# A change to a kernel

A Trainium2 kernel in Tile for eight cores. Each change is traced through the code before it is run; then its result is given, and at the end why.

## The inputs

From the reference program:

~~~python
kernel_name = 'mk_decoder_postln_d1_seqx_r4_14c534'
~~~

The reference program's inputs, by name, type and shape, before any split over the cores:

~~~text
x: bfloat16 [4, 512, 256]
ctx_1024: bfloat16 [4, 512, 256]
L0_attn_Wq: bfloat16 [256, 128]
L0_attn_Wk: bfloat16 [256, 128]
L0_attn_Wg1: bfloat16 [256, 16]
L0_attn_Wg2: bfloat16 [16, 128]
L0_attn_Wv: bfloat16 [256, 256]
L0_attn_Wg: bfloat16 [256, 256]
L0_attn_bg: bfloat16 [256]
L0_attn_Wo: bfloat16 [256, 256]
L0_xattn_W_q: bfloat16 [256, 256]
L0_xattn_W_k: bfloat16 [256, 256]
L0_xattn_W_v: bfloat16 [256, 256]
L0_xattn_W_o: bfloat16 [256, 256]
L0_xattn_b_o: bfloat16 [256]
L0_ffn_W_r: bfloat16 [256, 256]
L0_ffn_W_k: bfloat16 [256, 256]
L0_ffn_W_v: bfloat16 [256, 256]
L0_ffn_mu_r: bfloat16 [256]
L0_ffn_mu_k: bfloat16 [256]
~~~

## The kernel

This version passes the check below.

~~~python
import numpy as np
import concourse.bass as bass
import concourse.tile as tile
from concourse import mybir
from concourse.libnrt import PhysicalAddress, get_dma_mask_from_physical, logical_to_physical_core_id
BF = mybir.dt.bfloat16
F32 = mybir.dt.float32
ACTF = mybir.ActivationFunctionType
ALU = mybir.AluOpType
AX = mybir.AxisListType
GROUPS = [list(range(8))]
def input_shard_spec():
    b = (("core_a", "core_b"), None, None)
    return {"x": b, "ctx_1024": b}
def _consts():
    p = np.arange(128)
    ident = np.eye(128)
    ones = np.ones((128, 128))
    ones128 = np.full((128, 128), 1.0 / 128.0)
    later = (p[:, None] > p[None, :]).astype(np.float64)
    ind = (p[:, None] // 8 == np.arange(16)[None, :]).astype(np.float64)
    bd = (p[:, None] // 8 == np.arange(256)[None, :] // 16).astype(np.float64)
    return np.concatenate([ident, ones, ones128, later, ind, bd], axis=1)
def _np_bf16(a):
    import ml_dtypes
    return np.ascontiguousarray(a).astype(ml_dtypes.bfloat16)
def kernel(tc: tile.TileContext, ins: dict, outs: list) -> None:
    nc = tc.nc
    out = outs[0]
    cst_d = nc.inline_tensor(_np_bf16(_consts()), name="cst_tab")
    qm = (np.arange(128)[:, None] // 16 == np.arange(8)[None, :]).astype(np.float64)
    qmask_d = nc.inline_tensor(_np_bf16(np.repeat(qm[:, :, None], 128, axis=2)), name="qmask_tab")
    core = np.zeros((8, 128, 1))
    core[1::2] = 1.0
    core_d = nc.inline_tensor(core.astype(np.float32), name="core_tab")
    from contextlib import ExitStack
    V, A, G = nc.vector, nc.scalar, nc.gpsimd
    mm = nc.tensor.matmul
    with ExitStack() as es:
        sb = es.enter_context(tc.sbuf_pool(name="sb", bufs=1))
        ps2 = es.enter_context(tc.psum_pool(name="ps2", bufs=2))
        ps = es.enter_context(tc.psum_pool(name="ps", bufs=3))
        psa = es.enter_context(tc.psum_pool(name="psa", bufs=1))
        def S(shape, dt, name):
            return sb.tile(shape, dt, name=name)
        def P2(shape, name, dt=F32):
            return ps2.tile(shape, dt, name=name, tag="big")
        def P1(shape, name, dt=F32):
            return ps.tile(shape, dt, name=name, tag="one")
        def PA(shape, name, dt=F32):
            return psa.tile(shape, dt, name=name, tag="av")
        es.enter_context(tc.manual_schedule())
        todo = []
        def at(t, fn, *a):
            todo.append((t, len(todo), fn, a))
        epsc = S([128, 1], F32, "epsc")
        eps8 = S([128, 1], F32, "eps8")
        c40 = S([128, 1], F32, "c40")
        mhalf = S([128, 1], F32, "mhalf")
        G.memset(mhalf[:], -0.5)
        zero = S([128, 128], BF, "zero")
        wg1 = S([128, 2, 128], BF, "wg1")
        wg2 = S([128, 128], BF, "wg2")
        recv = S([128, 2], BF, "recv")
        every = [S([128, 8, 256], BF, f"every{T}") for T in range(2)]
        V.memset(wg1[:], 0.0)
        V.memset(wg2[:], 0.0)
        V.memset(epsc[:], 1e-5)
        V.memset(eps8[:], 8e-5)
        V.memset(c40[:], 40.0)
        V.memset(zero[:], 0.0)
        V.memset(recv[:], 0.0)
        rows = S([1, 8, 256], BF, "rows")
        x_d, c_d = ins["x"], ins["ctx_1024"]
        cst = S([128, 784], BF, "cst")
        xo = S([128, 2, 256], BF, "xo")
        xp = S([128, 2, 256], BF, "xp")
        ctx = S([128, 4, 256], BF, "ctx")
        flag = S([128, 1], F32, "flag")
        def wload(eng, name, cols, key):
            t = S([128, 2, cols], BF, name)
            eng.dma_start(out=t[:], in_=ins[key][:, :].rearrange("(n p) c -> p n c", p=128))
            return t
        def bload(eng, name, key):
            t = S([128, 256], BF, name)
            eng.dma_start(out=t[:], in_=ins[key][None, :].to_broadcast((128, 256)))
            return t
        wv = wload(nc.scalar, "wv", 256, "L0_attn_Wv")
        nc.scalar.dma_start(out=cst[:, 0:128], in_=cst_d[:, 0:128])
        nc.scalar.dma_start(out=wg1[:, :, 0:16], in_=ins["L0_attn_Wg1"][:, :].rearrange("(n p) c -> p n c", p=128))
        nc.scalar.dma_start(out=wg2[0:16, :], in_=ins["L0_attn_Wg2"][:, :])
        nc.scalar.preload_act_table_set("natural_log_exp_and_others")
        pid = nc.sync.partition_id()
        half = pid % 2
        nc.sync.dma_start(out=xo[:], in_=x_d[0, bass.ds(half * 256, 256), :].rearrange("(n p) c -> p n c", p=128))
        nc.sync.dma_start(out=xp[:], in_=x_d[0, 0:256, :].rearrange("(n p) c -> p n c", p=128))
        wk = wload(nc.sync, "wk", 128, "L0_attn_Wk")
        wq = wload(nc.sync, "wq", 128, "L0_attn_Wq")
        nc.sync.dma_start(out=flag[:], in_=core_d[bass.ds(pid, 1), :, :].rearrange("a p c -> p (a c)"))
        wg = wload(nc.sync, "wg", 256, "L0_attn_Wg")
        bg = bload(nc.sync, "bg", "L0_attn_bg")
        nc.sync.dma_start(out=ctx[:], in_=c_d[0].rearrange("(n p) c -> p n c", p=128))
        xwk = wload(nc.sync, "xwk", 256, "L0_xattn_W_k")
        xwv = wload(nc.sync, "xwv", 256, "L0_xattn_W_v")
        wo = wload(nc.sync, "wo", 256, "L0_attn_Wo")
        xwq = wload(nc.sync, "xwq", 256, "L0_xattn_W_q")
        bo = bload(nc.sync, "bo", "L0_xattn_b_o")
        xwo = wload(nc.sync, "xwo", 256, "L0_xattn_W_o")
        fwr = wload(nc.sync, "fwr", 256, "L0_ffn_W_r")
        fwk = wload(nc.sync, "fwk", 256, "L0_ffn_W_k")
        fwv = wload(nc.sync, "fwv", 256, "L0_ffn_W_v")
        mu = S([128, 2, 2], BF, "mu")
        qmask = S([128, 8, 128], BF, "qmask")
        nc.gpsimd.dma_start(out=cst[:, 128:784], in_=cst_d[:, 128:784])
        with nc.allow_non_contiguous_dma(reason="256 two-byte values each"):
            nc.gpsimd.dma_start(out=mu[:, 0, :], in_=ins["L0_ffn_mu_r"].rearrange("(n p) -> p n", p=128))
            nc.gpsimd.dma_start(out=mu[:, 1, :], in_=ins["L0_ffn_mu_k"].rearrange("(n p) -> p n", p=128))
        nc.gpsimd.dma_start(out=qmask[:], in_=qmask_d[:, :, :])
        ident = cst[:, 0:128]
        ones = cst[:, 128:256]
        ones128 = cst[:, 256:384]
        later = cst[:, 384:512]
        ind = cst[:, 512:528]
        bdm = cst[:, 528:784]
        va = S([128, 4, 16, 17], BF, "va")
        G.memset(va[:, :, :, 16:17], 1.0)
        def transpose(dst, src):
            nc.tensor.transpose(dst, src, ident)
        psum = {}
        def tsl(T):
            return slice(T * 128, (T + 1) * 128)
        def transposes(src, j, name):
            pt = psum[name] = P1([128, 2, 256], name, BF)
            for i in range(2):
                for c in range(2):
                    transpose(pt[:, c, i * 128 : (i + 1) * 128], src[:, j + i, c * 128 : (c + 1) * 128])
        wvc = S([128, 2, 256], BF, "wvc")
        wvm = S([128, 32], F32, "wvm")
        wvr = S([128, 2, 16, 16, 8], BF, "wvr")
        def head_means():
            V.tensor_reduce(wvm[:], wv[:].rearrange("p c (h v) -> p (c h) v", v=16), AX.X, ALU.add)
            V.tensor_scalar(wvm[:], wvm[:], 1.0 / 16.0, None, ALU.mult)
        def centre(c):
            V.tensor_tensor(
                wvc[:, c, :].rearrange("p (h v) -> p h v", v=16),
                wv[:, c, :].rearrange("p (h v) -> p h v", v=16),
                wvm[:, 16 * c : 16 * c + 16].unsqueeze(2).to_broadcast((128, 16, 16)),
                ALU.subtract,
            )
        def replicate(eng, c, b):
            eng.tensor_copy(
                out=wvr[:, c, 8 * b : 8 * b + 8],
                in_=wvc[:, c, :].rearrange("p (h v) -> p v h", v=16)[:, 8 * b : 8 * b + 8, :].unsqueeze(3).to_broadcast((128, 8, 16, 8)),
            )
        wg1T = S([128, 256], BF, "wg1T")
        wgg = S([128, 2, 128], BF, "wgg")
        def g1t():
            p = psum["g1"] = P1([128, 256], "g1p", BF)
            for c in range(2):
                transpose(p[:, c * 128 : (c + 1) * 128], wg1[:, c, :])
        def g12():
            p = psum["g12"] = P1([128, 2, 128], "ggp")
            for c in range(2):
                mm(p[:, c, :], lhsT=wg1T[:, c * 128 : (c + 1) * 128], rhs=wg2[:], start=True, stop=True)
        xoT = S([128, 2, 256], BF, "xoT")
        xpT = S([128, 2, 256], BF, "xpT")
        qkT = S([128, 2, 256], BF, "qkT")
        ga = S([128, 2, 128], F32, "ga")
        lown = S([128, 2, 128], F32, "lown")
        g = S([128, 2, 128], F32, "g")
        gz = S([128, 8, 128], F32, "gz")
        def lanes(name, w_, T):
            p = psum[name, T] = P1([128, 128], name)
            for c in range(2):
                mm(p[:], lhsT=w_[:, c, :], rhs=xoT[:, c, tsl(T)], start=c == 0, stop=c == 1)
        def lcopy(name, i, T):
            A.copy(out=qkT[:, i, tsl(T)], in_=psum[name, T][:])
        def gates_a(T):
            A.activation(ga[:, T, :], psum["kg", T][:], ACTF.Abs)
        def gates_a2(T):
            A.activation(ga[:, T, :], ga[:, T, :], ACTF.Exp, scale=-1.0)
        def gates_b(T):
            A.activation(ga[:, T, :], ga[:, T, :], ACTF.Ln, bias=1.0)
        def gates_c(T):
            V.scalar_tensor_tensor(lown[:, T, :], psum["kg", T][:], 0.0, ga[:, T, :], ALU.min, ALU.subtract)
        def gates_d(T):
            A.activation(g[:, T, :], lown[:, T, :], ACTF.Exp, scale=1.0 / 16.0)
        def gates_rep():
            G.memset(gz[:, :, 0:1], 0.0)
            G.tensor_copy(out=gz[:, :, 1:128], in_=g[:, 1, 1:128].unsqueeze(1).to_broadcast((128, 8, 127)))
        vrs = S([128, 2, 2, 8, 128], BF, "vrs")
        u = S([128, 2, 2, 8, 128], BF, "u")
        st = S([128, 2, 2, 8, 128], BF, "st")
        w = S([128, 2, 2, 8, 128], BF, "w")
        def values(name, T, b, j0=0, n=8):
            vr = psum[name] = P2([128, n, 128], name)
            for j in range(n):
                for c in range(2):
                    mm(vr[:, j, :], lhsT=wvr[:, c, 8 * b + j0 + j].rearrange("p h k -> p (h k)"), rhs=xoT[:, c, tsl(T)], start=c == 0, stop=c == 1)
        def vcopy(name, T, b):
            A.copy(out=vrs[:, T, b], in_=psum[name][:])
        def umul(eng, T, b, j0=0, n=8, name=None):
            src = psum[name][:] if name else vrs[:, T, b, j0 : j0 + n]
            eng.tensor_tensor(u[:, T, b, j0 : j0 + n], src, qkT[:, 0, tsl(T)].unsqueeze(1).to_broadcast((128, n, 128)), ALU.mult)
        def wmul(eng, T, b, j0=0, n=8):
            eng.tensor_tensor(w[:, T, b, j0 : j0 + n], st[:, T, b, j0 : j0 + n], qkT[:, 1, tsl(T)].unsqueeze(1).to_broadcast((128, n, 128)), ALU.mult)
        def scan(T, b, j, n=1):
            V.tensor_tensor_scan(
                st[:, T, b, j : j + n, :].rearrange("p j f -> p (j f)"),
                g[:, T, :] if n == 1 else gz[:, 0:n, :].rearrange("p j f -> p (j f)"),
                u[:, T, b, j : j + n, :].rearrange("p j f -> p (j f)"),
                0.0,
                ALU.mult,
                ALU.add,
            )
        at(2.6, head_means)
        at(3.5, centre, 0)
        at(3.5, g1t)
        at(3.9, lambda: V.tensor_copy(out=wg1T[:], in_=psum["g1"][:]))
        at(4.0, replicate, G, 0, 0)
        at(4.1, centre, 1)
        at(4.3, g12)
        at(4.45, replicate, V, 1, 0)
        at(4.5, transposes, xo, 0, "xoTp")
        at(5.0, lambda: V.tensor_copy(out=wgg[:], in_=psum["g12"][:]))
        at(5.0, replicate, G, 0, 1)
        at(5.1, transposes, xp, 0, "xpTp")
        at(5.15, lambda: A.copy(out=xoT[:, :, 128:256], in_=psum["xoTp"][:, :, 128:256]))
        at(5.4, lambda: V.tensor_copy(out=xoT[:, :, 0:128], in_=psum["xoTp"][:, :, 0:128]))
        at(5.45, lambda: V.tensor_copy(out=xpT[:], in_=psum["xpTp"][:]))
        at(5.6, lanes, "kg", wgg, 1)
        at(5.7, lanes, "k", wk, 1)
        at(5.8, replicate, V, 1, 1)
        at(5.85, values, "vr10a", 1, 0, 0, 4)
        at(5.9, gates_a, 1)
        at(5.9, gates_a2, 1)
        at(6.4, lcopy, "k", 0, 1)
        at(6.5, gates_b, 1)
        at(6.9, gates_c, 1)
        at(7.0, umul, V, 1, 0, 0, 4, "vr10a")
        at(7.1, gates_d, 1)
        at(7.3, values, "vr10b", 1, 0, 4, 4)
        at(7.5, gates_rep)
        at(7.8, scan, 1, 0, 0)
        at(7.8, scan, 1, 0, 1)
        at(7.8, scan, 1, 0, 2)
        at(7.8, scan, 1, 0, 3)
        at(8.9, umul, V, 1, 0, 4, 4, "vr10b")
        at(9.7, scan, 1, 0, 4)
        at(9.7, scan, 1, 0, 5)
        at(9.7, scan, 1, 0, 6)
        at(9.7, scan, 1, 0, 7)
        at(8.2, values, "vr11", 1, 1)
        at(9.1, vcopy, "vr11", 1, 1)
        at(10.0, lanes, "q", wq, 1)
        at(10.6, lcopy, "q", 1, 1)
        at(10.4, umul, G, 1, 1, 4, 4)
        at(11.5, umul, G, 1, 1, 0, 4)
        at(12.8, wmul, G, 1, 0)
        at(14.9, scan, 1, 1, 0, 4)
        at(12.4, scan, 1, 1, 4, 4)
        at(16.0, wmul, V, 1, 1)
        tm = [(1, 0), (1, 1), (0, 0)]
        gt = S([128, 3, 128], F32, "gt")
        ltok = S([128, 3, 128], BF, "ltok")
        vt = S([128, 3, 256], BF, "vt")
        er = S([128, 3, 128], F32, "er")
        kt = S([128, 3, 128], BF, "kt")
        dec = S([128, 2, 128], F32, "dec")
        qd = S([128, 3, 128], BF, "qd")
        bds = S([128, 2, 256], BF, "bds")
        def tokens(name, w_, pool):
            p = psum[name] = pool([128, 3, 128], name)
            for i, (a, n) in enumerate(tm):
                for c in range(2):
                    mm(p[:, i, :], lhsT=(xoT, xpT)[a][:, c, tsl(n)], rhs=w_[:, c, :], start=c == 0, stop=c == 1)
        def tvalues(i):
            a, n = tm[i]
            p = psum["vp%d" % i] = P1([128, 256], "vp")
            for c in range(2):
                mm(p[:], lhsT=(xoT, xpT)[a][:, c, tsl(n)], rhs=wvc[:, c, :], start=c == 0, stop=c == 1)
        def tvcopy(i):
            p = psum["vp%d" % i]
            if tm[i][0]:
                A.activation(vt[:, i, :], p[:], ACTF.Copy, scale=flag[:])
            else:
                A.copy(out=vt[:, i, :], in_=p[:])
        def tgates_a():
            A.activation(gt[:], psum["kt"][:], ACTF.Abs)
        def tgates_a2():
            A.activation(gt[:], gt[:], ACTF.Exp, scale=-1.0)
        def tgates_a3():
            A.activation(gt[:], gt[:], ACTF.Ln, bias=1.0)
        def tgates_b():
            V.scalar_tensor_tensor(ltok[:], psum["kt"][:], 0.0, gt[:], ALU.min, ALU.subtract)
        def suffix():
            rp = psum["rp"] = P1([128, 3, 128], "rp")
            mm(rp[:, 0, :], lhsT=later, rhs=ltok[:, 0, :], start=True, stop=False)
            mm(rp[:, 0, :], lhsT=ones, rhs=ltok[:, 1, :], start=False, stop=True)
            mm(rp[:, 1, :], lhsT=later, rhs=ltok[:, 1, :], start=True, stop=True)
            mm(rp[:, 2, :], lhsT=later, rhs=ltok[:, 2, :], start=True, stop=True)
        def states():
            stp = psum["st"] = P1([128, 2, 256], "stp")
            mm(stp[:, 0, :], lhsT=kt[:, 0, :], rhs=vt[:, 0, :], start=True, stop=False)
            mm(stp[:, 0, :], lhsT=kt[:, 1, :], rhs=vt[:, 1, :], start=False, stop=True)
            mm(stp[:, 1, :], lhsT=kt[:, 2, :], rhs=vt[:, 2, :], start=True, stop=True)
        def decay(T):
            V.tensor_tensor_scan(dec[:, T, :], g[:, T, :], zero[:], 1.0, ALU.mult, ALU.add)
        def qdecay(T):
            G.tensor_tensor(qd[:, T, :], dec[:, T, :], qkT[:, 1, tsl(T)], ALU.mult)
        at(6.9, tokens, "kt", wgg, P1)
        at(7.6, tgates_a)
        at(7.6, tgates_a2)
        at(7.6, tgates_a3)
        at(8.85, tgates_b)
        at(9.2, suffix)
        at(9.6, tokens, "kp", wk, PA)
        at(10.2, lambda: A.activation(er[:], psum["rp"][:], ACTF.Exp, scale=1.0 / 16.0))
        for i in range(3):
            at(10.3 + i * 0.3, tvalues, i)
            at(10.8 + i * 0.4, tvcopy, i)
        at(12.0, lambda: V.tensor_tensor(kt[:], psum["kp"][:], er[:], ALU.mult))
        at(12.2, states)
        at(13.5, lambda: V.tensor_tensor(bds[:], psum["st"][:], bdm.unsqueeze(1).to_broadcast((128, 2, 256)), ALU.mult))
        at(11.3, lanes, "kg", wgg, 0)
        at(11.4, lanes, "k", wk, 0)
        at(11.5, lanes, "q", wq, 0)
        at(11.9, gates_a, 0)
        at(11.9, gates_a2, 0)
        at(12.3, gates_b, 0)
        at(12.35, lcopy, "k", 0, 0)
        at(12.36, lcopy, "q", 1, 0)
        at(12.7, gates_c, 0)
        at(12.8, gates_d, 0)
        at(14.0, decay, 1)
        at(14.1, decay, 0)
        at(14.2, qdecay, 1)
        at(14.25, qdecay, 0)
        at(15.85, lambda: A.activation(qd[:, 2, :], qd[:, 1, :], ACTF.Copy, scale=dec[:, 0, 127:128]))
        at(12.3, values, "vr00", 0, 0)
        at(15.0, vcopy, "vr00", 0, 0)
        at(13.5, values, "vr01", 0, 1)
        at(17.3, vcopy, "vr01", 0, 1)
        at(16.0, umul, G, 0, 0, 0, 4)
        at(17.95, umul, G, 0, 0, 4, 4)
        at(19.0, umul, G, 0, 1, 0, 4)
        at(20.35, umul, G, 0, 1, 4, 4)
        ez = S([128, 2, 256], F32, "ez")
        zc = S([128, 2, 256], F32, "zc")
        gate = S([128, 2, 256], F32, "gate")
        def gate_mm(T):
            zp = psum["z%d" % T] = P1([128, 256], "zp")
            for c in range(2):
                mm(zp[:], lhsT=xoT[:, c, tsl(T)], rhs=wg[:, c, :], start=c == 0, stop=False)
            mm(zp[:], lhsT=ones128, rhs=bg[:], start=False, stop=True)
        def gate_a(T):
            A.activation(zc[:, T, :], psum["z%d" % T][:], ACTF.Relu, bias=c40[:])
        def gate_a2(T):
            A.activation(ez[:, T, :], zc[:, T, :], ACTF.Exp, scale=-1.0, bias=c40[:])
        def gate_b(T):
            A.activation(ez[:, T, :], ez[:, T, :], ACTF.Ln, bias=1.0)
        def gate_b2(T):
            A.activation(ez[:, T, :], ez[:, T, :], ACTF.Exp, scale=-1.0)
        def gate_out(T):
            V.scalar_tensor_tensor(gate[:, T, :], zc[:, T, :], 40.0, ez[:, T, :], ALU.subtract, ALU.mult)
        at(12.2, gate_mm, 1)
        at(12.9, gate_a, 1)
        at(12.9, gate_a2, 1)
        at(16.15, gate_b, 1)
        at(16.15, gate_b2, 1)
        at(16.8, gate_out, 1)
        at(21.6, gate_mm, 0)
        at(22.9, gate_a, 0)
        at(22.9, gate_a2, 0)
        at(24.0, gate_b, 0)
        at(24.0, gate_b2, 0)
        at(25.8, gate_out, 0)
        x2 = S([128, 2, 256], BF, "x2")
        x2T = S([128, 2, 260], BF, "x2T")
        x1s = S([128, 2, 256], BF, "x1s")
        qbds = S([128, 2, 2, 8, 128], BF, "qbds")
        mvs, rss, st6s = {}, {}, {}
        POW = ("t0l1", "t1l2")
        def ln_stats(yp, name, n=128):
            st6 = S([n, 6], F32, name + "6")
            mvs[name] = S([n, 2], F32, name + "mv")
            st6s[name] = st6
            V.bn_stats(out=st6[:], in_=yp)
        def ln_aggr(name):
            V.bn_aggr(out=mvs[name][:], in_=st6s[name][:])
            if name in POW:
                V.tensor_scalar(mvs[name][:, 1:2], mvs[name][:, 1:2], 1e-5, None, ALU.add)
        def ln_rs(name):
            n = mvs[name].shape[0]
            rs = rss[name] = S([n, 1], F32, name + "rs")
            if name in POW:
                G.tensor_tensor(rs[:], mvs[name][:, 1:2], mhalf[0:n], ALU.pow)
                return
            A.activation(rs[:], mvs[name][:, 1:2], ACTF.Ln, bias=epsc[0:n])
        def ln_rs2(name):
            if name not in POW:
                A.activation(rss[name][:], rss[name][:], ACTF.Exp, scale=-0.5)
        def ln_out(yp, name, dst):
            V.tensor_scalar(dst, yp, mvs[name][:, 0:1], rss[name][:], ALU.subtract, ALU.mult)
        def transpose_tile(src, name):
            pt = psum[name] = P1([128, 2, 128], name, BF)
            for c in range(2):
                transpose(pt[:, c, :], src[:, c * 128 : (c + 1) * 128])
        sqs = S([128, 2, 256], F32, "sqs")
        ss = S([128, 2, 16], F32, "ss")
        ogs = S([128, 2, 256], F32, "ogs")
        ogn = S([128, 2, 256], BF, "ogn")
        ogT = S([128, 2, 2, 128], BF, "ogT")
        x1T = S([128, 2, 2, 128], BF, "x1T")
        qs = S([128, 2, 2, 128], BF, "qs")
        def o_mm(T):
            op = psum["o%d" % T] = P1([128, 256], "op")
            opv = op[:].rearrange("p (h v) -> p h v", v=16)
            mm(op[:], lhsT=qd[:, T, :], rhs=bds[:, T, :], start=True, stop=False, skip_group_check=True)
            if T == 1:
                mm(op[:], lhsT=qd[:, 2, :], rhs=bds[:, 0, :], start=False, stop=False, skip_group_check=True)
            for b in range(2):
                for j in range(8):
                    mm(opv[:, :, 8 * b + j], lhsT=w[:, T, b, j, :], rhs=ind, start=False, stop=True, skip_group_check=True)
        def o_sq(T):
            op = psum["o%d" % T]
            A.activation(sqs[:, T, :], op[:], ACTF.Square)
        def o_sum(T):
            V.tensor_reduce(ss[:, T, :], sqs[:, T, :].rearrange("p (h v) -> p h v", v=16), AX.X, ALU.add)
        def o_gate(T):
            V.tensor_tensor(ogs[:, T, :], psum["o%d" % T][:], gate[:, T, :], ALU.mult)
        def o_rs(T):
            A.activation(ss[:, T, :], ss[:, T, :], ACTF.Ln, scale=1.0 / 16.0, bias=eps8[:])
        def o_rs2(T):
            A.activation(ss[:, T, :], ss[:, T, :], ACTF.Exp, scale=-0.5)
        def o_norm(T):
            V.tensor_tensor(
                ogn[:, T, :].rearrange("p (h v) -> p h v", v=16),
                ogs[:, T, :].rearrange("p (h v) -> p h v", v=16),
                ss[:, T, :].unsqueeze(2).to_broadcast((128, 16, 16)),
                ALU.mult,
            )
        def y1_mm(T):
            yp = psum["y1%d" % T] = P1([128, 256], "y1")
            mm(yp[:], lhsT=ident, rhs=xo[:, T, :], start=True, stop=False)
            for c in range(2):
                mm(yp[:], lhsT=ogT[:, T, c, :], rhs=wo[:, c, :], start=False, stop=c == 1)
        def q_mm(T):
            qp = psum["q%d" % T] = P1([128, 2, 128], "qp")
            for d in range(2):
                for c in range(2):
                    mm(qp[:, d, :], lhsT=xwq[:, c, d * 128 : (d + 1) * 128], rhs=x1T[:, T, c, :], start=c == 0, stop=c == 1)
        def q_bd(T, d):
            V.tensor_tensor(qbds[:, T, d], qmask[:], qs[:, T, d, :].unsqueeze(1).to_broadcast((128, 8, 128)), ALU.mult)
        def evac(copy, dst, name):
            copy(out=dst, in_=psum[name][:])
        def y1_stats(T):
            ln_stats(psum["y1%d" % T][:], "t%dl1" % T)
        def y2_stats(T):
            ln_stats(psum["y2%d" % T][:], "t%dl2" % T)
        def y1_aggr(T):
            ln_aggr("t%dl1" % T)
        def y2_aggr(T):
            ln_aggr("t%dl2" % T)
        also = {o_sum: o_gate, o_rs: o_rs2, y1_stats: y1_aggr, y2_stats: y2_aggr, ln_rs: ln_rs2}
        def tail(T, copy, times):
            n = "t%d" % T
            steps = [
                (o_mm, T),
                (o_sq, T),
                (o_sum, T),
                (o_rs, T),
                (o_norm, T),
                (transpose_tile, ogn[:, T, :], n + "og"),
                (evac, copy, ogT[:, T], n + "og"),
                (y1_mm, T),
                (y1_stats, T),
                (ln_rs, n + "l1"),
                (lambda: ln_out(psum["y1%d" % T][:], n + "l1", x1s[:, T, :]),),
                (transpose_tile, x1s[:, T, :], n + "x1"),
                (evac, copy, x1T[:, T], n + "x1"),
                (q_mm, T),
                (evac, copy, qs[:, T], "q%d" % T),
                (q_bd, T, 0),
                (q_bd, T, 1),
            ]
            assert len(steps) == len(times)
            for t, (fn, *a) in zip(times, steps):
                at(t, fn, *a)
                if fn in also:
                    at(t, also[fn], *a)
        tail(1, A.copy, [16.7, 17.0, 17.3, 17.65, 18.0, 18.4, 18.7, 19.0, 19.6, 20.1, 20.4, 21.0, 21.3, 21.6, 22.0, 22.3, 22.9])
        at(17.7, scan, 0, 0, 0)
        at(18.4, scan, 0, 0, 1)
        at(18.4, scan, 0, 0, 2)
        at(18.4, scan, 0, 0, 3)
        at(18.4, scan, 0, 0, 4)
        at(20.1, scan, 0, 0, 5)
        at(20.9, scan, 0, 0, 6)
        at(20.9, scan, 0, 0, 7)
        at(21.5, scan, 0, 1, 0)
        at(21.5, scan, 0, 1, 1)
        at(21.5, wmul, G, 0, 0)
        at(23.5, scan, 0, 1, 2)
        at(23.5, scan, 0, 1, 3)
        at(23.5, scan, 0, 1, 4)
        at(23.5, scan, 0, 1, 5)
        at(23.5, scan, 0, 1, 6)
        at(23.5, scan, 0, 1, 7)
        at(25.6, wmul, V, 0, 1)
        def warm_tile():
            psum["warm"] = PA([128, 512], "warm")
        def warm():
            if "warm" not in psum:
                warm_tile()
            mm(psum["warm"][:], lhsT=ident, rhs=wvr[:, 0, 0:4].rearrange("p a h k -> p (a h k)"), start=True, stop=True, skip_group_check=True)
        for t in (17.1, 17.2, 18.45, 18.5, 19.15, 19.3, 19.35, 21.1, 21.15, 21.4, 21.9, 22.0, 22.05, 22.1):
            at(t, warm)
        ctxT = S([128, 2, 512], BF, "ctxT")
        kcT = S([128, 2, 512], BF, "kcT")
        def kc_mm(d):
            p = psum["kc%d" % d] = P1([128, 512], "kcp")
            for c in range(2):
                mm(p[:], lhsT=xwk[:, c, d * 128 : (d + 1) * 128], rhs=ctxT[:, c, :], start=c == 0, stop=c == 1)
        def vc_mm(k):
            p = psum["vc%d" % k] = P1([128, 256], "vcp")
            for c in range(2):
                mm(p[:], lhsT=ctxT[:, c, k * 128 : (k + 1) * 128], rhs=xwv[:, c, :], start=c == 0, stop=c == 1)
        def vc_copy(k):
            A.copy(out=va[:, k, :, 0:16], in_=psum["vc%d" % k][:].rearrange("p (h v) -> p h v", v=16))
        for i, j in enumerate((0, 2)):
            at(14.6 + i * 0.1, transposes, ctx, j, "ctxTp%d" % i)
            at((18.2, 18.95)[i], lambda j=j, i=i: A.copy(out=ctxT[:, :, j * 128 : (j + 2) * 128], in_=psum["ctxTp%d" % i][:]))
        for d in range(2):
            at((19.45, 20.15)[d], kc_mm, d)
            at((20.1, 20.6)[d], lambda d=d: A.copy(out=kcT[:, d, :], in_=psum["kc%d" % d][:]))
        for k in range(4):
            at((20.8, 21.7, 22.1, 22.5)[k], vc_mm, k)
            at((21.5, 22.3, 22.55, 22.8)[k], vc_copy, k)
        muf = S([128, 2, 2], F32, "muf")
        omu = S([128, 2, 2], F32, "omu")
        wmix = S([128, 2, 2, 2, 256], BF, "wmix")
        wvT = S([128, 2, 256], BF, "wvT")
        fT = S([128, 2, 2, 256], BF, "fT")
        def mu_prep():
            G.tensor_copy(out=muf[:], in_=mu[:])
            G.tensor_scalar(omu[:], muf[:], -1.0, 1.0, ALU.mult, ALU.add)
        def f_tr(i, wf):
            pt = psum["f%d" % i] = P1([128, 2, 256], "fwt", BF)
            for d in range(2):
                for c in range(2):
                    transpose(pt[:, c, d * 128 : (d + 1) * 128], wf[:, d, c * 128 : (c + 1) * 128])
        def f_scale(i, j):
            for c in range(2):
                V.tensor_scalar(wmix[:, i, j, c, :], fT[:, i, c, :], (muf, omu)[j][:, i, c : c + 1], None, ALU.mult)
        at(24.0, mu_prep)
        for i, wf in ((0, fwr), (1, fwk), (2, fwv)):
            t = (35.6, 36.4, 40.0)[i]
            at(t, f_tr, i, wf)
            at(t + 0.3, evac, V.tensor_copy, fT[:, i] if i < 2 else wvT[:], "f%d" % i)
            if i < 2:
                at(t + 0.7, f_scale, i, 0)
                at(t + 0.7, f_scale, i, 1)
        units = [(T, d, k) for T in (1, 0) for d in range(2) for k in range(4)]
        pts = {}
        def scores(n):
            T, d, k = units[n]
            scp = psum["s%d" % n] = P2([128, 8, 128], "scp")
            for hh in range(2):
                mm(scp[:, 4 * hh : 4 * hh + 4, :], lhsT=kcT[:, d, k * 128 : (k + 1) * 128], rhs=qbds[:, T, d, 4 * hh : 4 * hh + 4, :], start=True, stop=True)
        def expo(n):
            pts[n] = sb.tile([128, 8, 128], BF, name="pt", tag="pt", bufs=6)
            A.activation(pts[n][:], psum["s%d" % n][:], ACTF.Exp, scale=0.25)
        def av(n):
            T, d, k = units[n]
            if d + k == 0:
                psum["av%d" % T] = PA([128, 16, 17], "av")
            for h in range(8):
                mm(psum["av%d" % T][:, 8 * d + h, :], lhsT=pts[n][:, h, :], rhs=va[:, k, 8 * d + h, :], start=d + k + h == 0, stop=k == 3, skip_group_check=True)
        E1, E0 = 23.9, 33.0
        for n in range(16):
            t = E1 + 0.95 * n if n < 8 else E0 + 0.95 * (n - 8)
            at(t, expo, n)
            at(t - (1.2 if n < 2 else 0.9), scores, n)
            at(t + 0.95 if n < 8 else max(t + 0.95, 36.7 + 0.01 * n), av, n)
        tail(0, V.tensor_copy, [26.4, 26.65, 26.9, 27.6, 27.9, 28.3, 28.5, 28.7, 29.1, 29.6, 29.9, 30.4, 30.6, 30.9, 31.2, 31.5, 32.1])
        mbd = S([128, 2, 8, 16], BF, "mbd")
        pq = S([128, 2, 512], BF, "pq")
        nmax = S([128, 1], BF, "nmax")
        safe_f = S([1, 1], F32, "safe_f")
        safe = S([1, 1], mybir.dt.int32, "safe")
        reg = {}
        def m_mm():
            p = psum["m"] = P1([128, 2, 8, 16], "mq")
            for d in range(2):
                for c in range(2):
                    blk = xwq[:, c, d * 128 : (d + 1) * 128]
                    mm(p[:, d].rearrange("p h v -> p (h v)"), lhsT=blk, rhs=blk, start=c == 0, stop=c == 1)
        def m_mask():
            V.tensor_tensor(mbd[:], psum["m"][:], qmask[:, :, 0:16].unsqueeze(1).to_broadcast((128, 2, 8, 16)), ALU.mult)
        def kn_mm(d):
            p = psum["kn%d" % d] = P1([128, 512], "kn")
            mm(p[:], lhsT=mbd[:, d].rearrange("p h v -> p (h v)"), rhs=kcT[:, d, :], start=True, stop=True)
        def kn_mul(d):
            V.tensor_tensor(pq[:, d, :], psum["kn%d" % d][:], kcT[:, d, :], ALU.mult)
        def kn_sum():
            p = psum["n2"] = P1([128, 4, 2, 8], "n2")
            for k in range(4):
                for d in range(2):
                    mm(p[:, k, d, :], lhsT=pq[:, d, k * 128 : (k + 1) * 128], rhs=qmask[:, :, 0], start=True, stop=True)
        def kn_max():
            V.tensor_reduce(nmax[:], psum["n2"][:].rearrange("p k d h -> p (k d h)"), AX.X, ALU.max)
        def kn_t():
            p = psum["nt"] = P1([1, 128], "nt")
            mm(p[:], lhsT=nmax[:], rhs=ident, start=True, stop=True)
        def kn_cmp():
            V.tensor_reduce(safe_f[:], psum["nt"][:], AX.X, ALU.max)
        def kn_cmp2():
            V.tensor_scalar(safe[:], safe_f[:], 324.0, None, ALU.is_le)
        ENG = (mybir.EngineType.PE, mybir.EngineType.Activation, mybir.EngineType.DVE)
        def kn_load():
            reg["safe"] = nc.values_load(safe[0:1, 0:1], engines=ENG, min_val=0, max_val=1, skip_runtime_bounds_check_because="a comparison's result")
        at(27.4, m_mm)
        at(28.05, m_mask)
        at(32.0, kn_mm, 0)
        at(32.7, kn_mul, 0)
        at(32.9, kn_mm, 1)
        at(33.4, kn_mul, 1)
        at(34.0, kn_sum)
        at(34.3, kn_max)
        at(34.6, kn_t)
        at(34.8, kn_cmp)
        at(34.8, kn_cmp2)
        at(35.2, kn_load)
        negm = S([128, 128], BF, "negm")
        negmT = S([128, 128], BF, "negmT")
        mrow = S([128, 16], F32, "mrow")
        mbk = S([128, 2, 8, 128], BF, "mbk")
        def exact(T):
            pool = P1 if T else P2
            for d in range(2):
                for h in range(8):
                    p = pool([128, 512], "qk")
                    mm(p[:], lhsT=qbds[:, T, d, h, :], rhs=kcT[:, d, :], start=True, stop=True)
                    V.tensor_reduce(mrow[:, 8 * d + h : 8 * d + h + 1], p[:], AX.X, ALU.max)
            V.memset(negm[:], 0.0)
            V.tensor_scalar(negm[:, 0:16], mrow[:], -1.0, None, ALU.mult)
            p = pool([128, 128], "nm", BF)
            transpose(p[:], negm[:])
            V.tensor_copy(out=negmT[:], in_=p[:])
            for d in range(2):
                V.tensor_tensor(
                    mbk[:, d],
                    negmT[:].unsqueeze(1).to_broadcast((128, 8, 128)),
                    ident[:, 8 * d : 8 * d + 8].unsqueeze(2).to_broadcast((128, 8, 128)),
                    ALU.mult,
                )
            for d in range(2):
                for k in range(4):
                    for hh in range(2):
                        p = pool([128, 4, 128], "sx")
                        mm(p[:], lhsT=kcT[:, d, k * 128 : (k + 1) * 128], rhs=qbds[:, T, d, 4 * hh : 4 * hh + 4, :], start=True, stop=False)
                        mm(p[:], lhsT=ones, rhs=mbk[:, d, 4 * hh : 4 * hh + 4, :], start=False, stop=True)
                        pt = sb.tile([128, 4, 128], BF, name="px", tag="px", bufs=2)
                        A.activation(pt[:], p[:], ACTF.Exp, scale=0.25)
                        for h in range(4):
                            hd = 8 * d + 4 * hh + h
                            mm(psum["av%d" % T][:, hd, :], lhsT=pt[:, h, :], rhs=va[:, k, hd, :], start=d + k + hh + h == 0, stop=k == 3, skip_group_check=True)
        def guard(T):
            with tc.If(reg["safe"] == 0, preferred_fallthrough_block=False):
                exact(T)
        at(36.2, guard, 1)
        at(E0 + 0.95 * 8 + 0.25, guard, 0)
        at_ = S([128, 2, 256], BF, "at")
        atT = S([128, 2, 2, 128], BF, "atT")
        rc = S([128, 2, 16], F32, "rc")
        def a_norm(T):
            avp = psum["av%d" % T]
            V.reciprocal(rc[:, T, :], avp[:, :, 16])
            V.tensor_tensor(at_[:, T, :].rearrange("p (h v) -> p h v", v=16), avp[:, :, 0:16], rc[:, T, :].unsqueeze(2).to_broadcast((128, 16, 16)), ALU.mult)
        def y2_a(T):
            y2 = psum["y2%d" % T] = P1([128, 256], "y2")
            mm(y2[:], lhsT=ident, rhs=x1s[:, T, :], start=True, stop=False)
            mm(y2[:], lhsT=ones128, rhs=bo[:], start=False, stop=False)
        def y2_b(T):
            for c in range(2):
                mm(psum["y2%d" % T][:], lhsT=atT[:, T, c, :], rhs=xwo[:, c, :], start=False, stop=c == 1)
        def finish(T, times):
            n = "t%d" % T
            steps = [
                (a_norm, T),
                (transpose_tile, at_[:, T, :], n + "at"),
                (evac, V.tensor_copy, atT[:, T], n + "at"),
                (y2_a, T),
                (y2_b, T),
                (y2_stats, T),
                (ln_rs, n + "l2"),
                (lambda: ln_out(psum["y2%d" % T][:], n + "l2", x2[:, T, :]),),
                (transpose_tile, x2[:, T, :], n + "x2"),
                (evac, V.tensor_copy, x2T[:, :, 1 + T * 128 : 129 + T * 128], n + "x2"),
            ]
            assert len(steps) == len(times)
            for t, (fn, *a) in zip(times, steps):
                at(t, fn, *a)
                if fn in also:
                    at(t, also[fn], *a)
        finish(1, [36.3, 37.0, 37.3, 37.4, 37.7, 38.2, 38.7, 39.0, 39.6, 39.8])
        E = E0 + 0.95 * 8
        finish(0, [E + 0.5, E + 1.2, E + 1.5, E - 0.4, E + 1.7, E + 2.3, E + 3.0, E + 3.4, E + 4.0, E + 4.3])
        x3 = [S([128, 256], BF, f"x3{T}") for T in range(2)]
        x3row = S([1, 256], BF, "x3row")
        er_ = S([128, 2, 256], F32, "er_")
        kr = S([128, 2, 256], BF, "kr")
        ka = S([128, 2, 256], BF, "ka")
        y3T = S([128, 2, 256], BF, "y3T")
        G.memset(y3T[:, :, 128:129], 0.0)
        toks = (slice(0, 129), slice(129, 256))
        def f_tiles(T):
            if T:
                p = P1([128, 508], "frk")
                psum["r1"], psum["k1"] = (p[:, i * 254 : i * 254 + 254].rearrange("p (d f) -> p d f", d=2) for i in range(2))
            else:
                psum["r0"], psum["k0"] = P2([128, 2, 129], "fr")[:], P2([128, 2, 129], "fk")[:]
        def f_mm(T, w_, d):
            if w_ and d == 0:
                f_tiles(T)
            p = psum["rk"[w_] + "%d" % T]
            for i in range(2):
                for c in range(2):
                    x_ = x2T[:, c, slice(toks[T].start + 1 - i, toks[T].stop + 1 - i)]
                    mm(p[:, d, :], lhsT=wmix[:, w_, i, c, d * 128 : (d + 1) * 128], rhs=x_, start=d + i + c == 0 and w_ * T == 0, stop=i + c == 2, skip_group_check=True)
        def f_relu(T):
            A.activation(kr[:, :, toks[T]], psum["k%d" % T], ACTF.Relu)
        def f_square(T):
            V.tensor_tensor(ka[:, :, toks[T]], kr[:, :, toks[T]], kr[:, :, toks[T]], ALU.mult)
        def sig_a(T):
            A.activation(er_[:, :, toks[T]], psum["r%d" % T], ACTF.Exp, scale=-1.0)
        def sig_b(T):
            V.tensor_scalar(er_[:, :, toks[T]], er_[:, :, toks[T]], 1e18, 1.0, ALU.min, ALU.add)
        def sig_c(T):
            A.activation(er_[:, :, toks[T]], er_[:, :, toks[T]], ACTF.Ln)
        def sig_d(T):
            A.activation(er_[:, :, toks[T]], er_[:, :, toks[T]], ACTF.Exp, scale=-1.0)
        def o3_mm(T):
            n = toks[T].stop - toks[T].start
            fp = psum["fo%d" % T] = P1([128, 2, n], "fo")
            for d in range(2):
                for c in range(2):
                    mm(fp[:, d, :], lhsT=wvT[:, c, d * 128 : (d + 1) * 128], rhs=ka[:, c, toks[T]], start=d + c == 0, stop=c == 1, skip_group_check=True)
        def y3_mul(T):
            V.tensor_tensor(y3T[:, :, toks[T]], psum["fo%d" % T][:], er_[:, :, toks[T]], ALU.mult)
        LN3 = {1: (128, 1, 128), 0: (128, 0, 0), 2: (1, 1, 128)}
        def y3_a(L):
            n, T, _ = LN3[L]
            yp = psum["y3%d" % L] = P1([n, 256], "y3")
            mm(yp[:], lhsT=ident[:, 0:n], rhs=x2[:, T, :], start=True, stop=False, skip_group_check=True)
        def y3_b(L):
            n, _, t0 = LN3[L]
            for c in range(2):
                mm(psum["y3%d" % L][:, c * 128 : (c + 1) * 128], lhsT=y3T[:, c, t0 : t0 + n], rhs=ident, start=False, stop=True, skip_group_check=True)
        def y3_stats(L):
            ln_stats(psum["y3%d" % L][:], "l3%d" % L, LN3[L][0])
        def y3_out(L):
            ln_out(psum["y3%d" % L][:], "l3%d" % L, x3row[:] if L == 2 else x3[L][:])
        F1, F = 44.0, E + 4.6
        for T, t in ((1, F1), (0, F)):
            for w_ in (1, 0):
                for d in range(2):
                    at(t + 0.1, f_mm, T, w_, d)
            at(t + 0.7, f_relu, T)
            at(t + 0.8, sig_a, T)
            at(t + 1.0, f_square, T)
            at(t + 1.2, sig_b, T)
            at(t + 1.3, o3_mm, T)
            at(t + 1.6, sig_c, T)
            at(t + 1.9, sig_d, T)
            at(t + 2.1, y3_mul, T)
        for L, t in ((1, F1), (0, F), (2, F + 0.2)):
            at(t + 1.9, y3_a, L)
            at(t + 2.4, y3_b, L)
            at(t + 2.7, y3_stats, L)
            at(t + 3.05, ln_aggr, "l3%d" % L)
            at(t + 3.1, ln_rs, "l3%d" % L)
            at(t + 3.15, ln_rs2, "l3%d" % L)
            at(t + 3.6, y3_out, L)
        at(F - 0.5, lambda: V.tensor_copy(out=x2T[:, :, 0], in_=recv[:]))
        lastc = S([128, 2], BF, "lastc")
        def phys(arm, r):
            return logical_to_physical_core_id(arm.logical - arm.logical % 8 + r, arm.node_id_4)
        def send(arm, to, dst, src, sem):
            me = phys(arm, arm.logical % 8)
            pa = PhysicalAddress.from_phys(phys(arm, to), node_id=arm.node_id_4)
            cc.remote_dma(dst, src, remote_sem=sem, pid=pa.pnc, routing_id=pa.rid, dma_engine_mask=get_dma_mask_from_physical(me, phys(arm, to)))
        def incs(arm, senders, to):
            return sum(get_dma_mask_from_physical(phys(arm, r), phys(arm, to)).bit_count() for r in senders)
        ov = out[:, :, :].rearrange("b (h t p) c -> t p (b h) c", h=2, p=128)
        def exchange_last():
            G.tensor_copy(out=lastc[:], in_=x2T[:, :, 256])
            for arm in tc.SwitchCoreId([mybir.EngineType.Pool]):
                r = arm.logical % 8
                if r % 2 == 0:
                    send(arm, r + 1, recv[:], lastc[:], cc.sems[0])
                else:
                    cc.wait_inc(cc.sems[0], incs(arm, [r - 1], r), acquire=[recv[:]])
        def gather(T):
            for arm in tc.SwitchCoreId([mybir.EngineType.Pool, mybir.EngineType.SP]):
                r = arm.logical % 8
                if r:
                    send(arm, 0, every[T][:, r, :], x3[T][:], cc.sems[1 + T])
                    if T == 0:
                        send(arm, 0, rows[:, r, :], x3row[:], cc.sems[3])
                else:
                    nc.sync.dma_start(out=ov[T, :, 0, :], in_=x3[T][:])
                    if T == 0:
                        nc.sync.dma_start(out=ov[1, 0:1, 0, :], in_=x3row[:])
                    cc.wait_inc(cc.sems[1 + T], incs(arm, range(1, 8), 0), acquire=[every[T][:]])
                    nc.sync.dma_start(out=ov[T, :, 1:8, :], in_=every[T][:, 1:8, :])
                    if T == 0:
                        cc.wait_inc(cc.sems[3], incs(arm, range(1, 8), 0), acquire=[rows[:]])
                        nc.sync.dma_start(out=ov[1, 0:1, 1:8, :], in_=rows[:, 1:8, :])
        at(40.1, exchange_last)
        at(F1 + 3.9, gather, 1)
        at(F + 4.2, gather, 0)
        cc = es.enter_context(tc.collective(replica_groups=GROUPS, shared_outs=[recv[:], every[0][:], every[1][:], rows[:]], sems=4))
        for t, i, fn, a in sorted(todo, key=lambda e: e[:2]):
            fn(*a)
~~~

## The check

Each version is built for the chip and then run in the instruction-level simulator with its race detector on. The run must end, and the outputs must be finite and agree with the reference within bounds. A version can fail by a data race, a semaphore race, a deadlock, NaN or inf, wrong values, a read of memory that it has not written, or a refusal by the build. The simulator fills memory that was never written with NaN and refuses most reads of bytes that still belong to an earlier tile. Tile gives a tile its slot at its first write; tiles of one tag take their slots in the order in which the code first writes them, while other ready work may be reordered; a deadlock over slots is found when the kernel is built.

## Change 1, to the kernel above

~~~diff
--- before.py
+++ after.py
@@ -822,5 +822,26 @@
         at(F1 + 3.9, gather, 1)
         at(F + 4.2, gather, 0)
         cc = es.enter_context(tc.collective(replica_groups=GROUPS, shared_outs=[recv[:], every[0][:], every[1][:], rows[:]], sems=4))
-        for t, i, fn, a in sorted(todo, key=lambda e: e[:2]):
+        order = [
+            0, 1, 2, 3, 4, 5, 6, 7, 8, 9, 10, 11, 12, 13, 14, 15, 16, 17, 18, 19, 20, 21, 22, 23, 47, 24, 25,
+            26, 27, 48, 49, 50, 240, 270, 331, 28, 74, 114, 242, 79, 29, 168, 243, 30, 115, 32, 116, 244, 80,
+            31, 81, 33, 245, 117, 34, 118, 64, 65, 37, 82, 246, 119, 67, 138, 70, 180, 68, 83, 38, 247, 108,
+            139, 35, 179, 183, 109, 84, 36, 140, 182, 110, 141, 51, 186, 85, 69, 236, 185, 189, 72, 237, 272,
+            41, 238, 188, 142, 192, 273, 239, 263, 73, 143, 45, 191, 195, 332, 144, 194, 120, 145, 198, 121,
+            241, 146, 197, 201, 122, 75, 286, 123, 200, 287, 264, 204, 124, 86, 125, 111, 126, 207, 112, 203,
+            113, 42, 127, 265, 206, 210, 128, 129, 284, 266, 209, 131, 285, 288, 267, 55, 132, 213, 56, 268,
+            289, 133, 212, 269, 57, 44, 216, 58, 147, 219, 290, 271, 215, 59, 292, 152, 134, 148, 60, 149,
+            135, 153, 222, 136, 218, 154, 87, 155, 150, 151, 88, 93, 291, 62, 89, 293, 294, 94, 63, 90, 225,
+            95, 221, 169, 162, 170, 53, 163, 156, 171, 96, 310, 91, 172, 311, 157, 312, 97, 164, 92, 295, 165,
+            313, 98, 314, 160, 224, 161, 298, 315, 296, 299, 316, 300, 297, 333, 302, 166, 304, 66, 39, 301,
+            167, 71, 306, 40, 130, 137, 303, 256, 158, 257, 305, 99, 258, 159, 46, 259, 100, 227, 102, 307,
+            43, 101, 173, 228, 230, 103, 174, 308, 250, 229, 104, 52, 175, 231, 54, 251, 76, 232, 252, 176,
+            248, 77, 78, 253, 61, 177, 309, 181, 184, 187, 190, 105, 193, 196, 199, 202, 260, 262, 106, 107,
+            233, 205, 208, 211, 214, 249, 217, 220, 223, 226, 178, 234, 261, 274, 275, 277, 278, 235, 279,
+            254, 276, 280, 255, 281, 282, 283, 317, 324, 318, 325, 319, 326, 320, 327, 321, 328, 322, 329,
+            323, 330, 334,
+        ]
+        assert sorted(order) == list(range(len(todo)))
+        for i in order:
+            _, _, fn, a = todo[i]
             fn(*a)
~~~

### Trace

1. The only hunk replaces `for t, i, fn, a in sorted(todo, key=lambda e: e[:2])` with a hand-written list `order` and `todo[i]`. No shape, bank, semaphore constant or operand changes. What changes is the order in which instructions are written. That alters dependencies and queue order, and the first writes of tags "one" (3 slots), "big" (2), "av" (1) and "pt" (6).

2. Numbering of `todo`, taken from the `at` calls. `head_means` is 0, `values "vr10a"` 18, `tokens "kt"` 47, `tokens "kp"` 53, `states` 62.
   - `tail(1)` has 17 steps. The `also` entries add `o_gate`, `o_rs2`, `y1_aggr` and `ln_rs2`, so it takes 99 to 119. `o_mm` is 99, `y1_mm` 108, the lambda `ln_out` 113, the x1 transpose 114, `q_mm` 116, `q_bd` 118 and 119.
   - Scans and wmul take 120 to 137, warms 138 to 151, and ctx, kc and vc 152 to 167. `mu_prep` is 168 and the f work 169 to 178.
   - The unit loop appends `expo`, `scores`, `av` in that order for each n, so they are 179+3n, 180+3n and 181+3n, up to 226.
   - `tail(0)` takes 227 to 247, the m and kn steps 248 to 259, the guards 260 and 261.
   - `finish(1)` is 262 to 273, `finish(0)` 274 to 285, the ffn 286 to 309, the y3 steps 310 to 330, the recv copy 331, `exchange_last` 332 and the gathers 333 and 334. That makes 335 entries, and the list ends in 334, so the numbering agrees with the assert.

3. Does Python stop on a missing dictionary key? `psum["q1"]` is made by 116 before 117. `rss["t1l1"]` is made by 111 before 113, and `rss["t0l1"]` by 239 before 241. `psum["r1"]` and `psum["k1"]` are made by 286, before 290. `reg["safe"]` is set by 259 before 260. Each `pts[n]` is made by an expo that precedes its av. `psum["av1"]` is made by 181 and `psum["av0"]` by 205, each before its other users. No key error appears, so tracing can finish.

4. Early entries: 0 to 23, then 47, 24, 25, 26, 27, 48 follow the old order. 240 and 270 are `ln_rs2` on names in `POW`, which emit nothing. 331 copies `recv`, memset at the start. It now stands before 332, so on the odd core nothing makes the copy wait until the exchange delivers its column. `x2T[:, :, 0]` could then hold zeros on the second half.

5. Next comes `28, 74, 114, 242`. Is x1s written by then? 114 is `transpose_tile(x1s[:, 1, :], ...)`. The only writers of `x1s` are the `ln_out` lambdas 113 and 241, and no memset covers it. 113 stands after `112, 203` and 241 after `121`, both much later. So the transpose reads a tile with no earlier write. A tile gets its slot at its first write, and that write comes after this read in the code, so it is ordered behind the read. The read has no written bytes to use.

6. The same inversion recurs.
   - 236 (`y1_mm(0)`) reads `ogT`, written by 235 near the end.
   - 272 reads `x2` before 271, and 263 reads `at_` before 262.
   - 180 (`scores(0)`) reads `kcT`, written by 157 and 159 far later.
   - 256 (`kn_t`) reads `nmax` before 255.

   These are true dependencies that the list turned around, not harmless shuffles.

7. Tag "one", three slots. Over the early stretch, kt (47) is live until 51. 114 and 242 make three, released by 115 and 243. 116 and 244 make three, released by 117 and 245. Then 64 and 65 are opened, and 70 releases k before 108. 236 follows 51. This stretch closes with no excess.

8. Tag "pt", six slots: `pts[n] = sb.tile([128, 8, 128], BF, name="pt", tag="pt", bufs=6)`. Its release is the matching `av(n)`. In the list the expos run 179, 182, 185, 188, 191, 194, 197 for n = 0 to 6, all early, up to 224 for n = 15. The first av, 181, stands after `178`-era entries: `..., 61, 177, 309, 181, 184, 187, 190, 105, ...`, behind all sixteen scores and all sixteen expos. In the passing version av(0) is timed at 24.85 and expo(6) at 29.6, so slots came free in time.

9. First trips: expos 0 to 5 take the six slots. Expo 6 (197) needs any one of the six slots, and the first to come free is the one that `av(0)` (181) frees when it has read `pts[0]`. Can av(0) run? It is on the tensor queue, behind 204 (`scores(8)`) under `tc.manual_schedule()`. `scores` takes tag "big", with two slots: s8 needs the slot of s6, released by expo 6. So expo 6 waits for av 0, av 0 stands behind scores 8, and scores 8 waits for expo 6. That is a cycle.

10. Could av(0) be moved ahead? It writes `psum["av1"]` in tag "av", which has one slot. In written order that tag goes first to the warm tile (138 to 151), then to kp (53), then to av1. Moreover 53 stands after 225, and kp is released by 61, still later. First writes of one tag keep code order, so av(0) cannot take the slot before kp, itself written after the last scores. Nothing breaks the cycle.

11. Middle and last trips only deepen it: n = 7 to 15 would need ten extra slots before the first av, against none free. The closing gathers 333 and 334 are never reached.

12. Weighing: the new order reads x1s, ogT, at_, x2, kcT and nmax before their writers. But the slots of "pt" and "big" form a closed wait on every schedule, and the slot of x1s is ordered behind its own reader. The slot cycle is found while the kernel is being built, before any simulated read. The forecast is a deadlock, with the unwritten read as the rival.

Verdict before the run: it deadlocks (chance of passing: 2 in 100).

### Result

The version deadlocked.

~~~text
concourse.bass_interp.DeadlockException: Deadlock detected!
Tile pt_1014 (needed by I-1015, InstActivation from kernel.py::573) is waiting for a slot of tag 'pt' (without tag= or offset=, a tile's tag is its name) of pool 'sb' (bufs=6); all of that tag's slots are held by pt_1004, pt_429, pt_440, pt_454, pt_469, pt_484.
Tile scp_1034 (needed by I-1035, InstMatmult from kernel.py::570) is waiting for a slot of tag 'big' of pool 'ps2' (bufs=2); all of that tag's slots are held by scp_1008, scp_1016.
If the tiles on a line above must be live at the same time, raise bufs= for their tag or give some of them another tag.
Core 0, ins I-1028, InstActivation from kernel.py::573 deadlocked waiting for instruction I-1015, InstActivation from kernel.py::573 to start in instruction I-1028
Core 0, ins I-1036, InstMatmult from kernel.py::570 deadlocked waiting for instruction I-1035, InstMatmult from kernel.py::570 to start in instruction I-1036
Core 0, ins I-1041, InstActivation from kernel.py::399 deadlocked waiting for instruction I-1028, InstActivation from kernel.py::573 to start in instruction I-1041
Core 0, ins I-1044, InstMatmult from kernel.py::570 deadlocked waiting for instruction I-1036, InstMatmult from kernel.py::570 to start in instruction I-1044
Core 0, ins I-1046, InstActivation from kernel.py::402 deadlocked waiting for instruction I-1041, InstActivation from kernel.py::399 to complete in instruction I-1046
Core 0, ins I-1048, InstActivation from kernel.py::573 deadlocked waiting for instruction I-1035, InstMatmult from kernel.py::570 to complete in instruction I-1048
Core 0, ins I-1048, InstActivation from kernel.py::573 deadlocked waiting for instruction I-1036, Ins
~~~

## Why change 1 failed

Another version passed the same check. Against the failing version (the hunks that bear on the fault; 2 others are left out):

~~~diff
--- before.py
+++ after.py
@@ -824,22 +824,22 @@
         cc = es.enter_context(tc.collective(replica_groups=GROUPS, shared_outs=[recv[:], every[0][:], every[1][:], rows[:]], sems=4))
         order = [
             0, 1, 2, 3, 4, 5, 6, 7, 8, 9, 10, 11, 12, 13, 14, 15, 16, 17, 18, 19, 20, 21, 22, 23, 47, 24, 25,
-            26, 27, 48, 49, 50, 240, 270, 331, 28, 74, 114, 242, 79, 29, 168, 243, 30, 115, 32, 116, 244, 80,
-            31, 81, 33, 245, 117, 34, 118, 64, 65, 37, 82, 246, 119, 67, 138, 70, 180, 68, 83, 38, 247, 108,
-            139, 35, 179, 183, 109, 84, 36, 140, 182, 110, 141, 51, 186, 85, 69, 236, 185, 189, 72, 237, 272,
-            41, 238, 188, 142, 192, 273, 239, 263, 73, 143, 45, 191, 195, 332, 144, 194, 120, 145, 198, 121,
-            241, 146, 197, 201, 122, 75, 286, 123, 200, 287, 264, 204, 124, 86, 125, 111, 126, 207, 112, 203,
-            113, 42, 127, 265, 206, 210, 128, 129, 284, 266, 209, 131, 285, 288, 267, 55, 132, 213, 56, 268,
-            289, 133, 212, 269, 57, 44, 216, 58, 147, 219, 290, 271, 215, 59, 292, 152, 134, 148, 60, 149,
-            135, 153, 222, 136, 218, 154, 87, 155, 150, 151, 88, 93, 291, 62, 89, 293, 294, 94, 63, 90, 225,
-            95, 221, 169, 162, 170, 53, 163, 156, 171, 96, 310, 91, 172, 311, 157, 312, 97, 164, 92, 295, 165,
-            313, 98, 314, 160, 224, 161, 298, 315, 296, 299, 316, 300, 297, 333, 302, 166, 304, 66, 39, 301,
-            167, 71, 306, 40, 130, 137, 303, 256, 158, 257, 305, 99, 258, 159, 46, 259, 100, 227, 102, 307,
-            43, 101, 173, 228, 230, 103, 174, 308, 250, 229, 104, 52, 175, 231, 54, 251, 76, 232, 252, 176,
-            248, 77, 78, 253, 61, 177, 309, 181, 184, 187, 190, 105, 193, 196, 199, 202, 260, 262, 106, 107,
-            233, 205, 208, 211, 214, 249, 217, 220, 223, 226, 178, 234, 261, 274, 275, 277, 278, 235, 279,
-            254, 276, 280, 255, 281, 282, 283, 317, 324, 318, 325, 319, 326, 320, 327, 321, 328, 322, 329,
-            323, 330, 334,
+            26, 27, 48, 49, 50, 240, 270, 28, 37, 29, 32, 168, 30, 38, 64, 31, 39, 53, 33, 79, 51, 41, 67, 34,
+            40, 52, 68, 35, 36, 55, 69, 54, 81, 42, 45, 56, 80, 57, 59, 43, 44, 58, 60, 87, 82, 61, 65, 72,
+            74, 88, 138, 62, 73, 76, 46, 89, 70, 66, 75, 139, 90, 83, 93, 63, 78, 91, 140, 141, 99, 92, 71,
+            84, 94, 100, 102, 152, 154, 101, 153, 248, 103, 120, 85, 142, 121, 155, 143, 122, 144, 104, 123,
+            95, 156, 105, 86, 124, 96, 158, 128, 157, 77, 145, 106, 125, 97, 107, 129, 146, 126, 159, 147,
+            108, 131, 127, 148, 109, 130, 160, 132, 149, 110, 150, 161, 111, 133, 162, 134, 112, 151, 113,
+            163, 135, 164, 114, 136, 115, 137, 116, 165, 117, 98, 166, 227, 118, 167, 228, 173, 230, 229, 180,
+            231, 183, 119, 232, 179, 233, 169, 249, 234, 182, 174, 235, 186, 236, 170, 185, 176, 189, 237,
+            188, 250, 238, 239, 192, 251, 191, 252, 241, 195, 253, 242, 194, 198, 243, 175, 244, 201, 172,
+            245, 254, 255, 181, 197, 184, 246, 187, 190, 193, 256, 196, 177, 200, 247, 204, 257, 258, 259,
+            171, 207, 203, 178, 206, 199, 202, 210, 209, 213, 212, 216, 215, 219, 260, 262, 222, 218, 263,
+            265, 264, 225, 266, 267, 205, 221, 208, 211, 214, 217, 220, 268, 224, 269, 223, 271, 226, 261,
+            274, 272, 273, 275, 332, 277, 276, 286, 278, 279, 288, 289, 280, 281, 287, 282, 283, 291, 290,
+            284, 293, 292, 331, 295, 285, 294, 296, 298, 297, 300, 301, 299, 303, 302, 305, 310, 311, 307,
+            304, 306, 308, 312, 317, 313, 309, 314, 315, 324, 318, 316, 325, 319, 333, 326, 320, 327, 321,
+            328, 322, 329, 323, 330, 334,
         ]
         assert sorted(order) == list(range(len(todo)))
         for i in order:
~~~

The new list writes the seventh `expo`, entry 197 (n = 6), before the first `av`, entry 181. `pts[n] = sb.tile(..., tag="pt", bufs=6)` has six slots, and each is freed only by its `av`. Expos 0 to 5 (179, 182, 185, 188, 191, 194) take them; the message shows six holders and pt_1014 waiting, by count likely `expo(6)`.

Tag "big" has two slots, held by scp_1008 and scp_1016, likely `scores(6)` and `scores(7)` (198, 201). scp_1034, likely `scores(8)` (204), needs the slot that `expo(6)` would free. `av(0)` stands later in the list, behind all sixteen scores, and the message's "to start" waits show the written order holding on each engine. So `expo(6)` waits for `av(0)`, which stands behind `scores(8)`, which waits for `expo(6)`.

The deciding rule, that a slot returns after its last reader and is granted in written order, fits the check's text and the message. The passing kernel sorted by time: `av(0)` at 24.85, `expo(6)` at 29.6. The hunk shown restores this: 181 precedes 197, and `tokens "kp"` (53), with its reader 61, stands far ahead of both. That cures it.

On a chip. The build stops while the instructions are being ordered, so no program exists and nothing reaches a chip.

The trace in hindsight. Steps 8 to 10 decided it, with the right cause. Step 8 is false in "stands after `178`-era entries": 178 stands behind 226, after all sixteen avs. Step 11 is false in "n = 7 to 15 would need ten extra slots": 7 to 15 are nine; the ten are n = 6 to 15.

Step 12's "the slot of x1s is ordered behind its own reader" is not what the message shows: the printed slot lines name only `pt` and `scp` tiles.

The inverted reads of steps 4 to 6 are in the list, but what they would yield was not run. The passing version has none: 113 precedes 114, 235 precedes 236, 271 precedes 272, 262 precedes 263, 157 and 159 precede 180, 255 precedes 256, and 332 precedes 331.

To carry over. When a change reorders written instructions under a manual schedule, count for each rotating tag how many tiles are first written before the first reader that frees one, and follow the engine queue of that reader for a wait, on this tag or another, that leads back to the same tag's next tile.
